# A change to a kernel

A Trainium2 kernel in Tile for eight cores. Each change is traced through the code before it is run; then its result is given, and at the end why.

## The inputs

From the reference program:

~~~python
kernel_name = 'mk_adaln_d1_jaxref_r4_11f3d8'
~~~

The reference program's inputs, by name, type and shape, before any split over the cores:

~~~text
L0_attn_hidden_states: bfloat16 [4, 1024, 512]
L0_attn_q_w: bfloat16 [512, 512]
L0_attn_q_b: bfloat16 [512]
L0_attn_k_w: bfloat16 [32, 512]
L0_attn_k_b: bfloat16 [32]
L0_attn_v_w: bfloat16 [32, 512]
L0_attn_v_b: bfloat16 [32]
L0_attn_o_w: bfloat16 [512, 512]
L0_attn_o_b: bfloat16 [512]
L0_ffn_SU_ug: bfloat16 [512]
L0_ffn_SU_dp: bfloat16 [2048]
L0_ffn_Wscale_ug: bfloat16 [4096]
L0_ffn_Wscale_dp: bfloat16 [512]
L0_ffn_W_up: bfloat16 [2048, 512]
L0_ffn_W_gate: bfloat16 [2048, 512]
L0_ffn_W_down: bfloat16 [512, 2048]
L0_c: bfloat16 [4, 512]
L0_wmod: bfloat16 [512, 3072]
~~~

## The kernel

This version passes the check below. Parts that the changes do not touch are left out, as marked.

~~~python
import math
from contextlib import ExitStack
from itertools import chain
import ml_dtypes
import numpy as np
import concourse.bass as bass
from concourse import mybir
from concourse.libnrt import ArmIdentity
from concourse.replica_groups import get_dma_mask_from_physical
BF = mybir.dt.bfloat16
F32 = mybir.dt.float32
AF = mybir.ActivationFunctionType
OP = mybir.AluOpType
AX = mybir.AxisListType
def input_shard_spec():
    ab = ("core_a", "core_b")
    abh = ("core_a", "core_b", "hbm")
    return {
        "L0_attn_hidden_states": (ab, None, None),
        "L0_wmod": (None, abh),
        "L0_ffn_W_up": (abh, None),
        "L0_ffn_W_gate": (abh, None),
        "L0_ffn_W_down": (abh, None),
    }
def _had(n):
    h = np.array([[1.0]])
    while h.shape[0] < n:
        h = np.block([[h, h], [h, -h]])
    return h
def _consts():
    ident = np.eye(128)
# ... lines 32 to 47 left out
def _flags():
    f = np.zeros((2, 128, 4))
    for p in range(2):
        for s in range(4):
            f[p, :, s] = 1.0 if (s % 2 == 1) == (p == 0) else 0.0
    return f.astype(ml_dtypes.bfloat16)
PLACE = {ArmIdentity(k, n=128).logical: ArmIdentity(k, n=128).pa for k in range(128)}
def _route(arm, rank):
    to = PLACE[arm.logical - arm.logical % 8 + rank]
    return to, get_dma_mask_from_physical(arm.pa.phys, to.phys)
def _arrivals(arm):
    first = arm.logical - arm.logical % 8
    return sum(bin(get_dma_mask_from_physical(PLACE[first + r].phys, PLACE[first].phys)).count("1") for r in range(1, 8))
RC_MIN, RC_MAX = 1e-30, 1e20
OWN = ([0, 3, 4, 7], [1, 2, 5, 6])
def kernel(tc, ins, outs):
    nc = tc.nc
    x_in = ins["L0_attn_hidden_states"]
    out = outs[0]
    pid = nc.partition_id()
    par = pid % 2
# ... lines 69 to 77 left out
    ):
        slow = []
        def mm(name, dtype=F32, shape=None):
            if slow:
                return PS.tile(shape or [128, 512], dtype, name=name, tag="ps")
            return PM.tile(shape or [128, 512], dtype, name=name, tag="mm")
        cst = P.tile([128, 640], BF, name="cst")
        ident = cst[:, 0:128]
# ... lines 86 to 89 left out
        crow = P.tile([4, 512], BF, name="crow")
        wm = P.tile([128, 4, 384], BF, name="wm")
        xo = P.tile([128, 4, 512], BF, name="xo")
        xt = P.tile([128, 4, 512], BF, name="xt", tag="txt")
        kvw = P.tile([64, 512], BF, name="kvw")
        qw = P.tile([128, 4, 512], BF, name="qw", tag="t4")
        NR = 65
        rows = P.tile([NR, 128], BF, name="rows")
        vbr = P.tile([1, 32], BF, name="vbr")
        flg = P.tile([128, 4], BF, name="flg")
        raw = P.tile([128, 3, 8, 128], BF, name="raw", tag="t6")
        ow = P.tile([128, 4, 512], BF, name="ow")
        modx = P.tile([128, 8, 8], F32, name="modx")
        wug = [P.tile([128, 8, 2, 4, 128], BF, name=f"wug{h}") for h in range(2)]
        wdn = P.tile([128, 8, 16, 64], BF, name="wdn")
        gat = [P.tile([128, 8, 512], BF, name=f"gat{s}") for s in range(3)]
        gat3 = [P.tile([128, 8, 256], BF, name=f"gat3{c}") for c in range(2)]
        cc = stack.enter_context(tc.collective(
            replica_groups=[list(range(8))],
            shared_outs=[modx[:], wug[0][:], wug[1][:], wdn[:]] + [g[:] for g in gat + gat3], sems=8))
        stack.enter_context(tc.manual_schedule(engines={
            mybir.EngineType.PE, mybir.EngineType.Activation, mybir.EngineType.DVE,
            mybir.EngineType.Pool, mybir.EngineType.SP}))
        ones = P.tile([128, 128], BF, name="ones")
        nc.vector.memset(ones[:], 1.0)
        warm = P.tile([128, 8], F32, name="warm")
        nc.scalar.activation(warm[:], ones[:, 0:8], AF.Tanh)
        mine_mod = P.tile([128, 8, 8], F32, name="mine_mod")
        nc.vector.memset(mine_mod[:], 0.0)
        vx = P.tile([128, 8, 33], BF, name="vx")
        vm = P.tile([128, 4, 33], BF, name="vm")
        nc.vector.memset(vx[:, :, 32:33], 1.0)
        mhalf = P.tile([128, 4], F32, name="mhalf")
        nc.vector.memset(mhalf[:], -0.5)
        own_t = [par, 3 - par, par + 4, 7 - par]
        oth_t = [1 - par, par + 2, 5 - par, par + 6]
        nc.sync.dma_start(out=crow[:], in_=ins["L0_c"][:, :])
        nc.sync.dma_start(out=cst[:], in_=cst_d[:, :])
        for s in range(4):
# ... lines 129 to 133 left out
        def raw_src(n):
            return ins[n][:, :].flatten().rearrange("(g q p) -> q g p", q=128, p=128)
# ... lines 136 to 142 left out
        nc.gpsimd.dma_start(out=rows[64:65, :].rearrange("o (g n) -> o g n", g=4),
                            in_=kb_row.unsqueeze(1).to_broadcast([1, 4, 32]))
        nc.sync.dma_start(out=vbr[:], in_=ins["L0_attn_v_b"].rearrange("(o n) -> o n", o=1))
        for s in range(4):
            nc.sync.dma_start(out=xt[:, s, :], in_=x_in[0, bass.ds(oth_t[s] * 128, 128), :])
# ... lines 148 to 153 left out
        class LN:
            def __init__(self, n):
                self.n = n
                self.mv = W.tile([128, 4, 2], F32, name="mv", bufs=3)
                self.rs = W.tile([128, 4], F32, name="rs", bufs=3)
                self.nm = W.tile([128, 4], F32, name="nm", bufs=3)
            def stat(self, i, src):
                st = W.tile([128, 6], F32, name="st", bufs=4)
                nc.vector.bn_stats(st[:], src)
                nc.vector.bn_aggr(self.mv[:, i, :], st[:])
            def root(self, a, b):
                ve = W.tile([128, 4], F32, name="ve", bufs=3)
                nc.vector.tensor_scalar(ve[:, a:b], self.mv[:, a:b, 1], 1e-5, 0.0, OP.add, OP.add)
                nc.gpsimd.tensor_tensor(out=self.rs[:, a:b], in0=ve[:, a:b], in1=mhalf[:, a:b], op=OP.pow)
            def neg(self, a, b):
                nc.vector.scalar_tensor_tensor(self.nm[:, a:b], self.mv[:, a:b, 0], -1.0, self.rs[:, a:b],
                                               OP.mult, OP.mult)
            def act(self, i, dst, src):
                nc.scalar.activation(dst, src, AF.Identity, bias=self.nm[:, i:i + 1], scale=self.rs[:, i:i + 1])
            def pool(self, i, dst, src):
                nc.gpsimd.tensor_scalar(dst, src, self.mv[:, i, 0:1], self.rs[:, i:i + 1], OP.subtract, OP.mult)
            def dve(self, i, dst, src):
                nc.vector.tensor_scalar(dst, src, self.mv[:, i, 0:1], self.rs[:, i:i + 1], OP.subtract, OP.mult)
        def heat(n):
            dum = mm("dum")
            for _ in range(n):
                nc.tensor.matmul(dum[:], ones[:], cst[:, 0:512], start=True, stop=True)
        mine_dn = P.tile([128, 16, 64], BF, name="mine_dn")
        mine_ug = [P.tile([128, 2, 4, 128], BF, name=f"mine_ug{h}") for h in range(2)]
        def prep_ug(h):
            s1s = []
            for i in range(2):
                p1 = mm("p1", shape=[128, 4, 128])
                for g in range(4):
                    nc.tensor.matmul(p1[:, g, :], raw[:, i, 4 * h + g, :], a4, start=True, stop=True)
                s1 = W.tile([128, 4, 4, 32], BF, name="s1")
                s1v, p1v = s1[:].rearrange("p c g i -> p g c i"), p1[:].rearrange("p g (c i) -> p g c i", c=4)
                if i == 0:
                    nc.scalar.copy(s1v, p1v)
                else:
                    nc.vector.tensor_copy(out=s1v, in_=p1v)
                s1s.append(s1)
                yield
            for i in range(2):
                p2 = mm("p2", shape=[128, 4, 128])
                nc.tensor.matmul(p2[:], h128, s1s[i][:], start=True, stop=True)
                nc.vector.tensor_tensor(out=mine_ug[h][:, i, :, :], in0=p2[:],
                                        in1=sus[:, 0:4].unsqueeze(2).to_broadcast([128, 4, 128]), op=OP.mult)
                if i == 0:
                    yield
            inc = cc.remote_dma_broadcast_einops(
                wug[h][:].rearrange("p r a c n -> p r (a c n)"), mine_ug[h][:].rearrange("p a c n -> p (a c n)"),
                remote_sem=cc.sems[1 + h], repeat="R p f -> S p R f")
            cc.wait_inc(cc.sems[1 + h], inc, acquire=[wug[h][:]])
            yield
        def prep_dn():
            s1s = []
            for g4 in range(2):
                p1 = mm("p1", shape=[128, 4, 128])
                for g in range(4):
                    nc.tensor.matmul(p1[:, g, :], raw[:, 2, 4 * g4 + g, :], a16, start=True, stop=True)
                s1 = W.tile([128, 4, 128], BF, name="s1")
                nc.vector.tensor_copy(out=s1[:], in_=p1[:])
                s1s.append(s1)
                yield
            for g4 in range(2):
                p3 = mm("p3", shape=[128, 4, 16, 8])
                nc.tensor.matmul(p3[:], h128, s1s[g4][:], start=True, stop=True)
                nc.vector.tensor_tensor(
                    out=mine_dn[:].rearrange("p c (g d) -> p g c d", d=8)[:, 4 * g4:4 * g4 + 4, :, :],
                    in0=p3[:],
                    in1=sus[:, 4:20].unsqueeze(1).unsqueeze(3).to_broadcast([128, 4, 16, 8]), op=OP.mult)
                if g4 == 0:
                    yield
            inc = cc.remote_dma_broadcast_einops(
                wdn[:].rearrange("p r c n -> p r (c n)"), mine_dn[:].rearrange("p c n -> p (c n)"),
                remote_sem=cc.sems[3], repeat="R p f -> S p R f")
            cc.wait_inc(cc.sems[3], inc, acquire=[wdn[:]])
            yield
        qT = P.tile([128, 4, 512], BF, name="qT")
        kT = P.tile([128, 1024], BF, name="kT")
        kTz = P.tile([128, 4, 1024], BF, name="kTz")
        nc.vector.memset(kTz[:], 0.0)
        def xn_t(half, ss, pts=None):
            pts = pts or [PS.tile([128, 2, 512], BF, name="pth", tag="ps") if half == 0 else mm("pth", BF, [128, 2, 512])
                          for _ in range(2)]
            for s in ss:
                for c in range(4):
                    nc.tensor.transpose(pts[c // 2][:, c % 2, 128 * s:128 * s + 128],
                                        xn[:, 4 * half + s, 128 * c:128 * c + 128], ident)
            return pts
        def h_evac(half, pts, act, c0=0, c1=512):
            for ch in range(4):
                dst, src = hT[:, ch, 512 * half + c0:512 * half + c1], pts[ch // 2][:, ch % 2, c0:c1]
                if (ch < 2) == act:
                    if act:
                        nc.scalar.activation(dst, src, AF.Identity, bias=modc[:, SA + ch:SA + ch + 1],
                                             scale=modc[:, CA + ch:CA + ch + 1])
                    else:
                        nc.vector.tensor_scalar(dst, src, modc[:, CA + ch:CA + ch + 1],
                                                modc[:, SA + ch:SA + ch + 1], OP.mult, OP.add)
        def k_proj(c0, c1):
            cs = slice(c0, c1)
            pkk = PA.tile([128, c1 - c0], F32, name="pkk", tag="pa")
            for k in range(4):
                nc.tensor.matmul(pkk[:], kwT[:, k, :, :], hT[:, k, cs], start=(k == 0), stop=(k == 3))
            nc.vector.tensor_scalar(kT[:, cs], pkk[:], cols[:, KB:KB + 1], 0.0, OP.add, OP.add)
            yield
            for g in range(4):
                nc.vector.tensor_copy(out=kTz[32 * g:32 * g + 32, g, cs], in_=kT[32 * g:32 * g + 32, cs])
            yield
        def v_proj(half):
            pv = PA.tile([128, 4, 32], F32, name="pv", tag="pa")
            for s in range(4):
                for k in range(4):
                    t0 = 512 * half + 128 * s
                    nc.tensor.matmul(pv[:, s, :], hT[:, k, t0:t0 + 128], vwT[:, k, :], start=(k == 0), stop=(k == 3))
            nc.vector.tensor_tensor(out=vx[:, 4 * half:4 * half + 4, 0:32], in0=pv[:],
                                    in1=vbb[:].unsqueeze(1).to_broadcast([128, 4, 32]), op=OP.add)
        def q_proj(c0):
            for f in range(4):
                pq = mm("pq", shape=[128, 256])
                for k in range(4):
                    nc.tensor.matmul(pq[:], qwT[:, k, 128 * f:128 * f + 128], hT[:, k, c0:c0 + 256],
                                     start=(k == 0), stop=(k == 3))
                if f % 2 or c0:
                    nc.vector.tensor_scalar(qT[:, f, c0:c0 + 256], pq[:], cols[:, f:f + 1], 0.0, OP.add, OP.add)
                else:
                    nc.scalar.activation(qT[:, f, c0:c0 + 256], pq[:], AF.Identity, bias=cols[:, f:f + 1], scale=1.0)
                if f % 2:
                    yield
        gob = P.tile([128, 512], BF, name="gob")
        gb = P.tile([128, 512], F32, name="gb")
        woT = P.tile([128, 4, 512], BF, name="woT", tag="t4")
        xr = P.tile([128, 4, 512], BF, name="xr")
        def row_bcast(e, dst):
            dgs = []
            for o in range(4):
                dg = W.tile([128, 128], BF, name="dg", bufs=4)
                nc.gpsimd.tensor_scalar(dg[:], ident, brow[:, e, o:o + 1], 0.0, OP.mult, OP.add)
                dgs.append(dg)
            yield
            pb = mm("pb")
            for o in range(4):
                nc.tensor.matmul(pb[:, 128 * o:128 * o + 128], ones[:], dgs[o][:], start=True, stop=True)
            nc.vector.tensor_copy(out=dst[:], in_=pb[:])
            yield
        def xr_steps():
            for s in range(4):
                nc.gpsimd.tensor_tensor(out=xr[:, s, :], in0=xo[:, s, :], in1=gob[:], op=OP.add)
                yield
        def wo_steps():
            for o in range(4):
                nc.gpsimd.tensor_scalar(ow[:, o, :], ow[:, o, :], gates[:, 0, o:o + 1], 0.0, OP.mult, OP.add)
            yield
            for k in range(4):
                pt = mm("pto", BF, [128, 1024])
                for o in range(4):
                    nc.tensor.transpose(pt[:, 128 * o:128 * o + 128], ow[:, o, 128 * k:128 * k + 128], ident)
                nc.vector.tensor_copy(out=woT[:, k, :], in_=pt[:, 0:512])
                yield
        gates = P.tile([128, 2, 4], F32, name="gates")
        sgh = P.tile([128, 16], F32, name="sgh")
        wprod = P.tile([128, 16], F32, name="wprod")
        brow = P.tile([128, 2, 4], F32, name="brow")
        modc = P.tile([128, 24], F32, name="modc")
        SA, CA, GA, SB, CB, GB = (4 * v for v in range(6))
        QB, SUG, SDP, OB, WSD, WSU, WSG, KB = 0, 4, 8, 24, 28, 32, 48, 64
# ... lines 322 to 324 left out
        cth = P.tile([128, 4, 4], F32, name="cth")
        nc.scalar.activation(cth[:], pcT[:], AF.Tanh, scale=0.5)
        csT = P.tile([128, 4, 4, 2], BF, name="csT")
# ... lines 328 to 330 left out
        xn = P.tile([128, 8, 512], BF, name="xn", tag="t8a")
        hT = P.tile([128, 4, 1024], BF, name="hT", tag="t8b")
        lo, lt = LN(4), LN(4)
        lo.stat(0, xo[:, 0, :])
        lo.stat(1, xo[:, 1, :])
        lo.root(0, 2)
# ... lines 337 to 345 left out
        inc = cc.remote_dma_broadcast_einops(modx[:], mine_mod[:], remote_sem=cc.sems[0],
                                             rearrange="R p S f -> S p R f")
        cc.wait_inc(cc.sems[0], inc, acquire=[modx[:]])
        lo.dve(0, xn[:, 0, :], xo[:, 0, :])
        lo.dve(1, xn[:, 1, :], xo[:, 1, :])
        lo.dve(2, xn[:, 2, :], xo[:, 2, :])
        lo.dve(3, xn[:, 3, :], xo[:, 3, :])
        qwT = P.tile([128, 4, 512], BF, name="qwT")
        kwT = P.tile([128, 4, 4, 32], BF, name="kwT")
        vwT = P.tile([128, 4, 32], BF, name="vwT")
        def qw_t(k, act):
            pt = mm("ptq", BF, [128, 1024])
            for o in range(4):
                nc.tensor.transpose(pt[:, 128 * o:128 * o + 128], qw[:, o, 128 * k:128 * k + 128], ident)
            if act:
                nc.scalar.copy(qwT[:, k, :], pt[:, 0:512])
            else:
                nc.vector.tensor_copy(out=qwT[:, k, :], in_=pt[:, 0:512])
# ... lines 364 to 366 left out
        cols = P.tile([128, NR], F32, name="cols")
        pvb = PA.tile([128, 32], F32, name="pvb", tag="pa")
        nc.tensor.matmul(pvb[:], ones[0:1, :], vbr[:], start=True, stop=True)
        vbb = P.tile([128, 32], F32, name="vbb")
        nc.vector.tensor_copy(out=cols[:], in_=prow[:, 0:NR])
        nc.vector.tensor_copy(out=vbb[:], in_=pvb[:])
        qw_t(0, True)
        pts = xn_t(0, range(0, 2))
        qw_t(1, True)
        pk = mm("pk", BF, [128, 1024])
        for k in range(4):
            nc.tensor.transpose(pk[:, 64 * k:64 * k + 64], kvw[:, 128 * k:128 * k + 128], ident[0:64, 0:64])
        pkv = pk[:, 0:256].rearrange("p (k t f) -> p k t f", k=4, t=2)
        nc.scalar.copy(kwT[:], pkv[:, :, 0, :].unsqueeze(2).to_broadcast([128, 4, 4, 32]))
        nc.scalar.copy(vwT[:], pkv[:, :, 1, :])
        xn_t(0, range(2, 4), pts)
        lt.stat(0, xt[:, 0, :])
        nc.vector.tensor_copy(out=modc[:].rearrange("p (r j) -> p r j", j=3), in_=modx[:, :, 0:3])
        for v in (CA, CB):
            nc.vector.tensor_scalar(modc[:, v:v + 4], modc[:, v:v + 4], 1.0, 0.0, OP.add, OP.add)
        h_evac(0, pts, True, 0, 256)
        h_evac(0, pts, False, 0, 256)
        qw_t(2, False)
        qw_t(3, False)
        h_evac(0, pts, True, 256, 512)
        h_evac(0, pts, False, 256, 512)
        sus = P.tile([128, 20], F32, name="sus")
        nc.vector.tensor_scalar(sus[:, 0:4], cols[:, SUG:SUG + 4], 1.0 / math.sqrt(512.0), 0.0, OP.mult, OP.add)
        nc.vector.tensor_scalar(sus[:, 4:20], cols[:, SDP:SDP + 16], 1.0 / math.sqrt(2048.0), 0.0, OP.mult, OP.add)
        G = nc.gpsimd
        for e, v in enumerate((GA, GB)):
            sg = W.tile([128, 4], F32, name="sg4")
            G.tensor_scalar(sg[:], modc[:, v:v + 4], 0.0, 0.0, OP.is_ge, OP.add)
            mg = W.tile([128, 4], F32, name="mg4")
            G.tensor_scalar(mg[:], modc[:, v:v + 4], 0.25, 0.0, OP.max, OP.add)
            ml = W.tile([128, 4], F32, name="ml4")
# ... lines 403 to 408 left out
        ug0, ug1, pdn, wo = prep_ug(0), prep_ug(1), prep_dn(), wo_steps()
        ro, rb, xrs = row_bcast(0, gob), row_bcast(1, gb), xr_steps()
        for _ in k_proj(0, 256):
            pass
        for _ in q_proj(0):
            pass
        next(ro)
        for s in range(1, 4):
            lt.stat(s, xt[:, s, :])
            if s % 2:
                lt.root(s - 1, s + 1)
        for s in range(4):
            lt.dve(s, xn[:, 4 + s, :], xt[:, s, :])
        def kv_other():
            v_proj(0)
            yield
            pts = xn_t(1, range(4))
            yield
            h_evac(1, pts, True)
            h_evac(1, pts, False)
            yield
            kp = k_proj(512, 1024)
            next(kp)
            yield
            next(kp)
            yield
        def kv_rest():
            v_proj(1)
            yield
            nc.gpsimd.tensor_tensor(out=vm[:], in0=vx[:, 4:8, :],
                                    in1=flg[:].unsqueeze(2).to_broadcast([128, 4, 33]), op=OP.mult)
            nc.vector.tensor_scalar(sgh[:], cols[:, WSG:WSG + 16], 0.5, 0.0, OP.mult, OP.add)
            nc.vector.tensor_tensor(out=wprod[:], in0=sgh[:], in1=cols[:, WSU:WSU + 16], op=OP.mult)
            yield
        scale = 1.0 / math.sqrt(32.0)
        t8a = P.tile([128, 2, 4, 512], BF, name="t8a", tag="t8a")
        attn = t8a[:, 0, :, :]
        xn2 = t8a[:, 1, :, :]
        x1 = P.tile([128, 4, 512], BF, name="x1", tag="t8b")
        units = []
        for s in range(4):
            for gp in range(2):
                blocks = [("o", s), ("t", s)] + [(w, j) for j in range(s) for w in ("o", "t")]
                for b, (kind, j) in enumerate(blocks):
                    units.append((s, gp, kind, j, b == 0, b == len(blocks) - 1))
        EARLY = 6
        order = [0, 2, 4, 6, 8, 10, 1, 3, 5, 7, 9, 11] + list(range(12, len(units)))
        pTe = P.tile([128, EARLY, 8, 128], BF, name="pTe", tag="t16")
        avo = [0, 1, 2, 3, 4, 6, 5, 7, 8, 10, 9, 11] + list(range(12, len(units)))
        for i, un in enumerate(units):
            if un[4] and i >= 12:
                avo[i], avo[i + 1] = i + 1, i
        avpos = {u: (units[i][4], units[i][5]) for i, u in enumerate(avo)}
        avs = {7: [0], 8: [1], 9: [2, 3], 10: [4, 6, 5], 11: [7], 12: [8, 10, 9], 13: [11]}
        for i in range(12, len(units)):
            avs.setdefault(i + 2, []).append(avo[i])
        qTs_of = []
        def q_swap():
            qTs_of.append(P.tile([128, 4, 256], BF, name="qTs", tag="txt"))
            for a in (0, 64):
                nc.gpsimd.tensor_copy(out=qTs_of[0][a:a + 64, :, :], in_=qT[64 - a:128 - a, :, 256:512])
                yield
        ps_of, pt_of, pa_of = {}, {}, {}
        rcs = P.tile([128, 8, 8, 1], F32, name="rcs")
        def qk(i):
            s, gp, kind, j, first, last = units[i]
            ps = PS.tile([128, 2, 4, 128], F32, name="ps", tag="ps")
            kc = 128 * j + (512 if kind == "t" else 0)
            for u in range(2):
                g = 2 * gp + u
                if s or kind == "o":
                    nc.tensor.matmul(ps[:, u, :, :], kTz[:, g, kc:kc + 128], qT[:, :, 128 * s:128 * s + 128],
                                     start=True, stop=True)
                else:
                    r = 32 * g
                    nc.tensor.matmul(ps[:, u, :, :], kT[r:r + 32, kc:kc + 128],
                                     qT[r:r + 32, :, 128 * s:128 * s + 128], start=True, stop=True)
            ps_of[i] = ps
        def qk4(a):
            for i in (a, a + 1):
                ps_of[i] = PS.tile([128, 2, 4, 128], F32, name="ps", tag="ps")
            for i in (a, a + 1):
                s, gp, kind, j, first, last = units[i]
                kc = 128 * j + (512 if kind == "t" else 0)
                for u in range(2):
                    if i == a:
                        r, q = 64 * gp + 32 * u, qT[:, :, 128 * s:128 * s + 128]
                    else:
                        r, q = 64 * (1 - gp) + 32 * u, qTs_of[0][:, :, 128 * (s - 2):128 * (s - 2) + 128]
                    nc.tensor.matmul(ps_of[i][:, u, :, :], kT[r:r + 32, kc:kc + 128], q[r:r + 32],
                                     start=True, stop=True)
        def ex(i):
            s, gp, kind, j, first, last = units[i]
            if order.index(i) < EARLY:
                pT = pTe[:, order.index(i), :, :]
            else:
                pT = W.tile([128, 8, 128], BF, name="pT", bufs=5)
            nc.scalar.activation(pT[:], ps_of.pop(i)[:].rearrange("p u f q -> p (u f) q"), AF.Exp, scale=scale)
            if kind == "o" and j == s:
                nc.gpsimd.affine_select(out=pT[:], in_=pT[:], pattern=[[0, 8], [1, 128]], compare_op=OP.is_ge,
                                        fill=0.0, base=0, channel_multiplier=-1)
            pt_of[i] = pT
        def av(i):
            s, gp, kind, j, first, last = units[i]
            first, last = avpos[i]
            if first:
                pa_of[0] = PA.tile([128, 8, 33], F32, name="pa", tag="pa")
            pa, pT = pa_of[0], pt_of.pop(i)
            v = vx[:, j, :] if kind == "o" else (vm[:, j, :] if j == s else vx[:, 4 + j, :])
            for e in range(8):
                nc.tensor.matmul(pa[:, e, :], pT[:, e, :], v, start=(first and e == 0), stop=(last and e == 7),
                                 skip_group_check=True)
            if last:
                rc = rcs[:, 2 * s + gp, :, :]
                nc.vector.reciprocal(rc, pa[:, :, 32:33])
                for u in range(2):
                    nc.vector.tensor_tensor(
                        out=attn[:, s, :].rearrange("p (f g d) -> p g f d", g=4, d=32)[:, 2 * gp + u],
                        in0=pa[:, 4 * u:4 * u + 4, 0:32],
                        in1=rc[:, 4 * u:4 * u + 4, :].to_broadcast([128, 4, 32]), op=OP.mult)
        good = P.tile([1, 1], mybir.dt.int32, name="good")
        def range_check():
            ge = P.tile([128, 64], F32, name="ge")
# ... lines 532 to 534 left out
            cnt = P.tile([128, 1], F32, name="cnt")
            nc.vector.tensor_reduce(out=cnt[:], in_=ge[:], axis=AX.X, op=OP.add)
            cntb = P.tile([128, 1], BF, name="cntb")
# ... lines 538 to 543 left out
        def slow_attention():
            cau = P.tile([128, 128], F32, name="cau")
# ... lines 546 to 548 left out
            flb = P.tile([128, 4], F32, name="flb")
            nc.vector.tensor_scalar(flb[:], flg[:], -1.0, 1e30, OP.add, OP.mult)
            for s in range(4):
                n = 128 * (s + 1)
                for h in range(16):
                    f, r = h // 4, 32 * (h % 4)
                    sc = P.tile([128, 2, 512], F32, name="sc", tag="t6")
                    for t in range(2):
                        px = mm("px")
                        nc.tensor.matmul(px[:, 0:n], qT[r:r + 32, f, 128 * s:128 * s + 128],
                                         kT[r:r + 32, 512 * t:512 * t + n], start=True, stop=True)
# ... lines 560 to 566 left out
                    mx = W.tile([128, 1], F32, name="mx")
                    nc.vector.tensor_reduce(out=mx[:], in_=sc[:, :, 0:n], axis=AX.XY, op=OP.max)
                    nc.vector.tensor_scalar(mx[:], mx[:], -scale, 0.0, OP.mult, OP.add)
                    pq = W.tile([128, 2, 512], BF, name="pq2", bufs=1)
# ... lines 571 to 575 left out
                    pT = W.tile([128, 8, 128], BF, name="pT", bufs=5)
# ... lines 577 to 579 left out
                    for j in range(s + 1):
                        for t in range(2):
                            nc.tensor.matmul(pa[:, 0:33], pT[:, 4 * t + j, :], vx[:, 4 * t + j, :],
                                             start=(j == 0 and t == 0), stop=(j == s and t == 1))
                    rx = W.tile([128, 1], F32, name="rx")
                    nc.vector.reciprocal(rx[:], pa[:, 32:33])
                    nc.vector.tensor_scalar(attn[:, s, 32 * h:32 * h + 32], pa[:, 0:32], rx[:], 0.0, OP.mult, OP.add)
        h2Ta = P.tile([128, 2, 4, 256], BF, name="h2Ta")
        def o_steps(s):
            pt = mm("pta", BF, [128, 1024])
            for k in range(4):
                nc.tensor.transpose(pt[:, 128 * k:128 * k + 128], attn[:, s, 128 * k:128 * k + 128], ident)
            aT = W.tile([128, 4, 128], BF, name="aT")
            nc.vector.tensor_copy(out=aT[:].rearrange("p k q -> p (k q)"), in_=pt[:, 0:512])
            yield
            po = mm("po")
            for k in range(4):
                nc.tensor.matmul(po[:], aT[:, k, :], woT[:, k, :], start=(k == 0), stop=(k == 3))
            nc.vector.tensor_tensor(out=x1[:, s, :], in0=po[:], in1=xr[:, s, :], op=OP.add)
            l = LN(1)
            l.stat(0, x1[:, s, :])
            l.root(0, 1)
            yield
            l.dve(0, xn2[:, s, :], x1[:, s, :])
            yield
            pt = mm("pt2", BF, [128, 4, 128])
            for k in range(4):
                nc.tensor.transpose(pt[:, k, :], xn2[:, s, 128 * k:128 * k + 128], ident)
            yield
            for k in range(4):
                nc.vector.tensor_scalar(h2Ta[:, s // 2, k, 128 * (s % 2):128 * (s % 2) + 128], pt[:, k, :],
                                        modc[:, CB + k:CB + k + 1], modc[:, SB + k:SB + k + 1], OP.mult, OP.add)
            yield
        gTa_of = []
        def gta(half, m, c0, c1):
            if not gTa_of:
                gTa_of.append(P.tile([128, 2, 16, 256], BF, name="gTa", tag="t16"))
            return gTa_of[0][:, half, m, c0:c1]
        def up_steps(half, c0=0, c1=256):
            n = c1 - c0
            for mi in range(16):
                r, hf = mi % 8, mi // 8
                m = 2 * r + hf
                if half and mi % 5 < 2:
                    pf = PS.tile([128, 2, n], F32, name="pfs", tag="ps")
                else:
                    pf = mm("pf", shape=[128, 2, n])
                for a in (1, 0):
                    for k in range(4):
                        nc.tensor.matmul(pf[:, a, :], wug[hf][:, r, a, k, :], h2Ta[:, half, k, c0:c1],
                                         start=(k == 0), stop=(k == 3))
                th = W.tile([128, n], F32, name="th", bufs=3)
                nc.scalar.activation(th[:], pf[:, 1, :], AF.Tanh, scale=sgh[:, m:m + 1])
                z = W.tile([128, n], BF, name="z", bufs=3)
                nc.vector.scalar_tensor_tensor(z[:], th[:], 1.0, pf[:, 1, :], OP.add, OP.mult)
                nc.vector.scalar_tensor_tensor(gta(half, m, c0, c1), pf[:, 0, :], wprod[:, m:m + 1], z[:],
                                               OP.mult, OP.mult)
                yield
        pd_of = {}
        def down(s):
            if not slow:
                pd_of[s] = mm("pd")
            for c in range(16):
                nc.tensor.matmul(pd_of[s][:], gta(s // 2, c, 128 * (s % 2), 128 * (s % 2) + 128), wdn[:, :, c, :],
                                 start=(c == 0), stop=(c == 15))
        def final(s):
            fin = gat[s][:, 0, :]
            nc.vector.tensor_tensor(out=fin, in0=pd_of[s][:], in1=gb[:], op=OP.mult)
            nc.vector.tensor_tensor(out=fin, in0=fin, in1=x1[:, s, :], op=OP.add)
        def store(dst, s, a, b):
            for p in range(2):
                t = OWN[p][s]
                nc.sync.dma_start(
                    out=out[:, 128 * t:128 * t + 128, a:b].rearrange("b p d -> p b d"),
                    in_=dst[:].rearrange("q (b t) d -> q t b d", t=2)[:, p, :, :])
        def gather(sem, parts):
            for arm in tc.SwitchCoreId([mybir.EngineType.Pool, mybir.EngineType.SP], n=128):
                rank = arm.logical % 8
                if rank:
                    to, mask = _route(arm, 0)
                    for dst, *_ in parts:
                        cc.remote_dma(dst[:, rank, :], dst[:, 0, :], remote_sem=cc.sems[sem], pid=to.pnc,
                                      routing_id=to.rid, dma_engine_mask=mask)
                else:
                    cc.wait_inc(cc.sems[sem], len(parts) * _arrivals(arm), acquire=[p[0][:, 1:8, :] for p in parts])
                    for part in parts:
                        store(*part)
# ... lines 667 to 669 left out
        ko, kv, qs, q2 = kv_other(), kv_rest(), q_swap(), q_proj(256)
        kb = k_proj(256, 512)
        plan = {
            1: [ko], 2: [ko], 3: [ko], 4: [ko, q2], 5: [ko, kv, kv, q2, kb], 6: [kb, wo, ug0], 7: [ug0, qs], 8: [ro, qs],
            9: [ug0, xrs], 10: [ug0, wo, xrs], 11: [wo, wo, o[0], xrs], 12: [wo, ug1, xrs], 13: [o[0]],
            14: [o[1], ug1], 15: [o[1]], 16: [o[0], ug1], 17: [o[0], o[0], o[1], ug1],
            19: [o[1], o[1]], 22: [pdn], 23: [pdn], 24: [pdn], 25: [pdn], 27: [rb], 30: [rb],
# ... lines 677 to 682 left out
        PAIR = 18
        def fill(rate):
            fill.acc += rate
            while fill.acc >= 1:
                next(ups, None)
                fill.acc -= 1
        fill.acc = 0.0
# ... lines 690 to 698 left out
        qk4(PAIR)
# ... lines 700 to 715 left out
        for _ in ups:
# ... lines 717 to 720 left out
        E = mybir.EngineType
# ... lines 722 to 744 left out
        for _ in up_steps(1, 0, 128):
# ... lines 746 to 749 left out
        for _ in up_steps(1, 128, 256):
            pass
        for h in range(2):
            pd = PS.tile([128, 256], F32, name="pdh", tag="ps")
# ... lines 754 to 761 left out
~~~

## The check

Each version is built for the chip and then run in the instruction-level simulator with its race detector on. The run must end, and the outputs must be finite and agree with the reference within bounds. A version can fail by a data race, a semaphore race, a deadlock, NaN or inf, wrong values, a read of memory that it has not written, or a refusal by the build. The simulator fills memory that was never written with NaN and refuses most reads of bytes that still belong to an earlier tile. Tile gives a tile its slot at its first write; tiles of one tag take their slots in the order in which the code first writes them, while other ready work may be reordered; a deadlock over slots is found when the kernel is built.

## Change 1, to the kernel above

~~~diff
--- before.py
+++ after.py
@@ -90,7 +90,6 @@
         crow = P.tile([4, 512], BF, name="crow")
         wm = P.tile([128, 4, 384], BF, name="wm")
         xo = P.tile([128, 4, 512], BF, name="xo")
-        xt = P.tile([128, 4, 512], BF, name="xt", tag="txt")
         kvw = P.tile([64, 512], BF, name="kvw")
         qw = P.tile([128, 4, 512], BF, name="qw", tag="t4")
         NR = 65
@@ -104,9 +103,13 @@
         wdn = P.tile([128, 8, 16, 64], BF, name="wdn")
         gat = [P.tile([128, 8, 512], BF, name=f"gat{s}") for s in range(3)]
         gat3 = [P.tile([128, 8, 256], BF, name=f"gat3{c}") for c in range(2)]
+        kTt = [P.tile([128, 512], BF, name=f"kT{t}") for t in range(2)]
+        kTzt = [P.tile([128, 4, 512], BF, name=f"kTz{t}") for t in range(2)]
+        vxt = [P.tile([128, 4, 33], BF, name=f"vx{t}") for t in range(2)]
         cc = stack.enter_context(tc.collective(
             replica_groups=[list(range(8))],
-            shared_outs=[modx[:], wug[0][:], wug[1][:], wdn[:]] + [g[:] for g in gat + gat3], sems=8))
+            shared_outs=[modx[:], wug[0][:], wug[1][:], wdn[:], kTt[1][:], kTzt[1][:], vxt[1][:]]
+            + [g[:] for g in gat + gat3], sems=10))
         stack.enter_context(tc.manual_schedule(engines={
             mybir.EngineType.PE, mybir.EngineType.Activation, mybir.EngineType.DVE,
             mybir.EngineType.Pool, mybir.EngineType.SP}))
@@ -116,13 +119,11 @@
         nc.scalar.activation(warm[:], ones[:, 0:8], AF.Tanh)
         mine_mod = P.tile([128, 8, 8], F32, name="mine_mod")
         nc.vector.memset(mine_mod[:], 0.0)
-        vx = P.tile([128, 8, 33], BF, name="vx")
         vm = P.tile([128, 4, 33], BF, name="vm")
-        nc.vector.memset(vx[:, :, 32:33], 1.0)
+        nc.vector.memset(vxt[0][:, :, 32:33], 1.0)
         mhalf = P.tile([128, 4], F32, name="mhalf")
         nc.vector.memset(mhalf[:], -0.5)
         own_t = [par, 3 - par, par + 4, 7 - par]
-        oth_t = [1 - par, par + 2, 5 - par, par + 6]
         nc.sync.dma_start(out=crow[:], in_=ins["L0_c"][:, :])
         nc.sync.dma_start(out=cst[:], in_=cst_d[:, :])
         for s in range(4):
@@ -143,8 +144,6 @@
         nc.gpsimd.dma_start(out=rows[64:65, :].rearrange("o (g n) -> o g n", g=4),
                             in_=kb_row.unsqueeze(1).to_broadcast([1, 4, 32]))
         nc.sync.dma_start(out=vbr[:], in_=ins["L0_attn_v_b"].rearrange("(o n) -> o n", o=1))
-        for s in range(4):
-            nc.sync.dma_start(out=xt[:, s, :], in_=x_in[0, bass.ds(oth_t[s] * 128, 128), :])
         for h in range(2):
             for i, n in enumerate(("L0_ffn_W_up", "L0_ffn_W_gate")):
                 nc.sync.dma_start(out=raw[:, i, 4 * h:4 * h + 4, :], in_=raw_src(n)[:, 4 * h:4 * h + 4, :])
@@ -231,20 +230,18 @@
             cc.wait_inc(cc.sems[3], inc, acquire=[wdn[:]])
             yield
         qT = P.tile([128, 4, 512], BF, name="qT")
-        kT = P.tile([128, 1024], BF, name="kT")
-        kTz = P.tile([128, 4, 1024], BF, name="kTz")
-        nc.vector.memset(kTz[:], 0.0)
-        def xn_t(half, ss, pts=None):
-            pts = pts or [PS.tile([128, 2, 512], BF, name="pth", tag="ps") if half == 0 else mm("pth", BF, [128, 2, 512])
-                          for _ in range(2)]
+        nc.vector.memset(kTzt[1][:], 0.0)
+        nc.vector.memset(kTzt[0][:], 0.0)
+        def xn_t(ss, pts=None):
+            pts = pts or [PS.tile([128, 2, 512], BF, name="pth", tag="ps") for _ in range(2)]
             for s in ss:
                 for c in range(4):
                     nc.tensor.transpose(pts[c // 2][:, c % 2, 128 * s:128 * s + 128],
-                                        xn[:, 4 * half + s, 128 * c:128 * c + 128], ident)
+                                        xn[:, s, 128 * c:128 * c + 128], ident)
             return pts
-        def h_evac(half, pts, act, c0=0, c1=512):
+        def h_evac(pts, act, c0, c1):
             for ch in range(4):
-                dst, src = hT[:, ch, 512 * half + c0:512 * half + c1], pts[ch // 2][:, ch % 2, c0:c1]
+                dst, src = hT[:, ch, c0:c1], pts[ch // 2][:, ch % 2, c0:c1]
                 if (ch < 2) == act:
                     if act:
                         nc.scalar.activation(dst, src, AF.Identity, bias=modc[:, SA + ch:SA + ch + 1],
@@ -252,24 +249,36 @@
                     else:
                         nc.vector.tensor_scalar(dst, src, modc[:, CA + ch:CA + ch + 1],
                                                 modc[:, SA + ch:SA + ch + 1], OP.mult, OP.add)
-        def k_proj(c0, c1):
-            cs = slice(c0, c1)
-            pkk = PA.tile([128, c1 - c0], F32, name="pkk", tag="pa")
-            for k in range(4):
-                nc.tensor.matmul(pkk[:], kwT[:, k, :, :], hT[:, k, cs], start=(k == 0), stop=(k == 3))
-            nc.vector.tensor_scalar(kT[:, cs], pkk[:], cols[:, KB:KB + 1], 0.0, OP.add, OP.add)
-            yield
-            for g in range(4):
-                nc.vector.tensor_copy(out=kTz[32 * g:32 * g + 32, g, cs], in_=kT[32 * g:32 * g + 32, cs])
-            yield
-        def v_proj(half):
-            pv = PA.tile([128, 4, 32], F32, name="pv", tag="pa")
+        def k_proj():
+            pkk = PA.tile([128, 512], F32, name="pkk", tag="pa")
+            for c0 in (0, 256):
+                cs = slice(c0, c0 + 256)
+                for k in range(4):
+                    nc.tensor.matmul(pkk[:, cs], kwT[:, k, :, :], hT[:, k, cs], start=(k == 0), stop=(k == 3))
+                if c0:
+                    nc.scalar.activation(kTt[0][:, cs], pkk[:, cs], AF.Identity, bias=cols[:, KB:KB + 1], scale=1.0)
+                else:
+                    nc.vector.tensor_scalar(kTt[0][:, cs], pkk[:, cs], cols[:, KB:KB + 1], 0.0, OP.add, OP.add)
+        def to_sibling(sem, pairs):
+            for arm in tc.SwitchCoreId([mybir.EngineType.Pool], n=128):
+                to, mask = _route(arm, arm.logical % 8 ^ 1)
+                for d, a in pairs:
+                    cc.remote_dma(d, a, remote_sem=cc.sems[sem], pid=to.pnc, routing_id=to.rid, dma_engine_mask=mask)
+                inc = len(pairs) * bin(mask).count("1")
+            return inc
+        def v_proj():
+            pv = mm("pv", shape=[128, 4, 32])
             for s in range(4):
                 for k in range(4):
-                    t0 = 512 * half + 128 * s
-                    nc.tensor.matmul(pv[:, s, :], hT[:, k, t0:t0 + 128], vwT[:, k, :], start=(k == 0), stop=(k == 3))
-            nc.vector.tensor_tensor(out=vx[:, 4 * half:4 * half + 4, 0:32], in0=pv[:],
+                    nc.tensor.matmul(pv[:, s, :], hT[:, k, 128 * s:128 * s + 128], vwT[:, k, :],
+                                     start=(k == 0), stop=(k == 3))
+            nc.vector.tensor_tensor(out=vxt[0][:, :, 0:32], in0=pv[:],
                                     in1=vbb[:].unsqueeze(1).to_broadcast([128, 4, 32]), op=OP.add)
+        def kz():
+            for g in range(4):
+                nc.vector.tensor_copy(out=kTzt[0][32 * g:32 * g + 32, g, :], in_=kTt[0][32 * g:32 * g + 32, :])
+                if g % 2:
+                    yield
         def q_proj(c0):
             for f in range(4):
                 pq = mm("pq", shape=[128, 256])
@@ -328,9 +337,9 @@
         nc.vector.scalar_tensor_tensor(csT[:], cth[:].unsqueeze(3).to_broadcast([128, 4, 4, 2]), 1.0,
                                        pcT[:].unsqueeze(3).to_broadcast([128, 4, 4, 2]), OP.add, OP.mult)
         heat(8)
-        xn = P.tile([128, 8, 512], BF, name="xn", tag="t8a")
-        hT = P.tile([128, 4, 1024], BF, name="hT", tag="t8b")
-        lo, lt = LN(4), LN(4)
+        xn = P.tile([128, 4, 512], BF, name="xn", tag="t8a")
+        hT = P.tile([128, 4, 512], BF, name="hT", tag="t8b")
+        lo = LN(4)
         lo.stat(0, xo[:, 0, :])
         lo.stat(1, xo[:, 1, :])
         lo.root(0, 2)
@@ -371,7 +380,7 @@
         nc.vector.tensor_copy(out=cols[:], in_=prow[:, 0:NR])
         nc.vector.tensor_copy(out=vbb[:], in_=pvb[:])
         qw_t(0, True)
-        pts = xn_t(0, range(0, 2))
+        pts = xn_t(range(0, 2))
         qw_t(1, True)
         pk = mm("pk", BF, [128, 1024])
         for k in range(4):
@@ -379,17 +388,16 @@
         pkv = pk[:, 0:256].rearrange("p (k t f) -> p k t f", k=4, t=2)
         nc.scalar.copy(kwT[:], pkv[:, :, 0, :].unsqueeze(2).to_broadcast([128, 4, 4, 32]))
         nc.scalar.copy(vwT[:], pkv[:, :, 1, :])
-        xn_t(0, range(2, 4), pts)
-        lt.stat(0, xt[:, 0, :])
+        xn_t(range(2, 4), pts)
         nc.vector.tensor_copy(out=modc[:].rearrange("p (r j) -> p r j", j=3), in_=modx[:, :, 0:3])
         for v in (CA, CB):
             nc.vector.tensor_scalar(modc[:, v:v + 4], modc[:, v:v + 4], 1.0, 0.0, OP.add, OP.add)
-        h_evac(0, pts, True, 0, 256)
-        h_evac(0, pts, False, 0, 256)
+        for c in (0, 256):
+            h_evac(pts, True, c, c + 256)
+            h_evac(pts, False, c, c + 256)
         qw_t(2, False)
         qw_t(3, False)
-        h_evac(0, pts, True, 256, 512)
-        h_evac(0, pts, False, 256, 512)
+        k_proj()
         sus = P.tile([128, 20], F32, name="sus")
         nc.vector.tensor_scalar(sus[:, 0:4], cols[:, SUG:SUG + 4], 1.0 / math.sqrt(512.0), 0.0, OP.mult, OP.add)
         nc.vector.tensor_scalar(sus[:, 4:20], cols[:, SDP:SDP + 16], 1.0 / math.sqrt(2048.0), 0.0, OP.mult, OP.add)
@@ -408,37 +416,19 @@
         G.tensor_tensor(out=brow[:, 1, :], in0=gates[:, 1, :], in1=cols[:, WSD:WSD + 4], op=OP.mult)
         ug0, ug1, pdn, wo = prep_ug(0), prep_ug(1), prep_dn(), wo_steps()
         ro, rb, xrs = row_bcast(0, gob), row_bcast(1, gb), xr_steps()
-        for _ in k_proj(0, 256):
-            pass
+        inc = to_sibling(8, [(kTt[1][:], kTt[0][:])] + [
+            (kTzt[1][32 * g:32 * g + 32, g, :], kTt[0][32 * g:32 * g + 32, :]) for g in range(4)])
+        cc.wait_inc(cc.sems[8], inc, acquire=[kTt[1][:], kTzt[1][:]])
         for _ in q_proj(0):
             pass
-        next(ro)
-        for s in range(1, 4):
-            lt.stat(s, xt[:, s, :])
-            if s % 2:
-                lt.root(s - 1, s + 1)
-        for s in range(4):
-            lt.dve(s, xn[:, 4 + s, :], xt[:, s, :])
-        def kv_other():
-            v_proj(0)
-            yield
-            pts = xn_t(1, range(4))
-            yield
-            h_evac(1, pts, True)
-            h_evac(1, pts, False)
-            yield
-            kp = k_proj(512, 1024)
-            next(kp)
-            yield
-            next(kp)
-            yield
-        def kv_rest():
-            v_proj(1)
-            yield
-            nc.gpsimd.tensor_tensor(out=vm[:], in0=vx[:, 4:8, :],
+        v_proj()
+        cc.wait_inc(cc.sems[9], to_sibling(9, [(vxt[1][:], vxt[0][:])]), acquire=[vxt[1][:]])
+        nc.vector.tensor_scalar(sgh[:], cols[:, WSG:WSG + 16], 0.5, 0.0, OP.mult, OP.add)
+        nc.vector.tensor_tensor(out=wprod[:], in0=sgh[:], in1=cols[:, WSU:WSU + 16], op=OP.mult)
+        kzs = kz()
+        def vms():
+            nc.gpsimd.tensor_tensor(out=vm[:], in0=vxt[1][:],
                                     in1=flg[:].unsqueeze(2).to_broadcast([128, 4, 33]), op=OP.mult)
-            nc.vector.tensor_scalar(sgh[:], cols[:, WSG:WSG + 16], 0.5, 0.0, OP.mult, OP.add)
-            nc.vector.tensor_tensor(out=wprod[:], in0=sgh[:], in1=cols[:, WSU:WSU + 16], op=OP.mult)
             yield
         scale = 1.0 / math.sqrt(32.0)
         t8a = P.tile([128, 2, 4, 512], BF, name="t8a", tag="t8a")
@@ -451,20 +441,19 @@
                 blocks = [("o", s), ("t", s)] + [(w, j) for j in range(s) for w in ("o", "t")]
                 for b, (kind, j) in enumerate(blocks):
                     units.append((s, gp, kind, j, b == 0, b == len(blocks) - 1))
-        EARLY = 6
-        order = [0, 2, 4, 6, 8, 10, 1, 3, 5, 7, 9, 11] + list(range(12, len(units)))
-        pTe = P.tile([128, EARLY, 8, 128], BF, name="pTe", tag="t16")
-        avo = [0, 1, 2, 3, 4, 6, 5, 7, 8, 10, 9, 11] + list(range(12, len(units)))
+        order = [0, 2, 1, 3] + list(range(4, len(units)))
+        avo = list(range(len(units)))
         for i, un in enumerate(units):
-            if un[4] and i >= 12:
+            if un[4] and i >= 4:
                 avo[i], avo[i + 1] = i + 1, i
         avpos = {u: (units[i][4], units[i][5]) for i, u in enumerate(avo)}
-        avs = {7: [0], 8: [1], 9: [2, 3], 10: [4, 6, 5], 11: [7], 12: [8, 10, 9], 13: [11]}
-        for i in range(12, len(units)):
+        avs = {4: [0], 5: [1, 2]}
+        avs[6] = [3]
+        for i in range(4, len(units)):
             avs.setdefault(i + 2, []).append(avo[i])
         qTs_of = []
         def q_swap():
-            qTs_of.append(P.tile([128, 4, 256], BF, name="qTs", tag="txt"))
+            qTs_of.append(P.tile([128, 4, 256], BF, name="qTs"))
             for a in (0, 64):
                 nc.gpsimd.tensor_copy(out=qTs_of[0][a:a + 64, :, :], in_=qT[64 - a:128 - a, :, 256:512])
                 yield
@@ -473,15 +462,15 @@
         def qk(i):
             s, gp, kind, j, first, last = units[i]
             ps = PS.tile([128, 2, 4, 128], F32, name="ps", tag="ps")
-            kc = 128 * j + (512 if kind == "t" else 0)
+            t, kc = int(kind == "t"), 128 * j
             for u in range(2):
                 g = 2 * gp + u
-                if s or kind == "o":
-                    nc.tensor.matmul(ps[:, u, :, :], kTz[:, g, kc:kc + 128], qT[:, :, 128 * s:128 * s + 128],
+                if s:
+                    nc.tensor.matmul(ps[:, u, :, :], kTzt[t][:, g, kc:kc + 128], qT[:, :, 128 * s:128 * s + 128],
                                      start=True, stop=True)
                 else:
                     r = 32 * g
-                    nc.tensor.matmul(ps[:, u, :, :], kT[r:r + 32, kc:kc + 128],
+                    nc.tensor.matmul(ps[:, u, :, :], kTt[t][r:r + 32, kc:kc + 128],
                                      qT[r:r + 32, :, 128 * s:128 * s + 128], start=True, stop=True)
             ps_of[i] = ps
         def qk4(a):
@@ -489,20 +478,17 @@
                 ps_of[i] = PS.tile([128, 2, 4, 128], F32, name="ps", tag="ps")
             for i in (a, a + 1):
                 s, gp, kind, j, first, last = units[i]
-                kc = 128 * j + (512 if kind == "t" else 0)
+                t, kc = int(kind == "t"), 128 * j
                 for u in range(2):
                     if i == a:
                         r, q = 64 * gp + 32 * u, qT[:, :, 128 * s:128 * s + 128]
                     else:
                         r, q = 64 * (1 - gp) + 32 * u, qTs_of[0][:, :, 128 * (s - 2):128 * (s - 2) + 128]
-                    nc.tensor.matmul(ps_of[i][:, u, :, :], kT[r:r + 32, kc:kc + 128], q[r:r + 32],
+                    nc.tensor.matmul(ps_of[i][:, u, :, :], kTt[t][r:r + 32, kc:kc + 128], q[r:r + 32],
                                      start=True, stop=True)
         def ex(i):
             s, gp, kind, j, first, last = units[i]
-            if order.index(i) < EARLY:
-                pT = pTe[:, order.index(i), :, :]
-            else:
-                pT = W.tile([128, 8, 128], BF, name="pT", bufs=5)
+            pT = W.tile([128, 8, 128], BF, name="pT", bufs=5)
             nc.scalar.activation(pT[:], ps_of.pop(i)[:].rearrange("p u f q -> p (u f) q"), AF.Exp, scale=scale)
             if kind == "o" and j == s:
                 nc.gpsimd.affine_select(out=pT[:], in_=pT[:], pattern=[[0, 8], [1, 128]], compare_op=OP.is_ge,
@@ -514,7 +500,7 @@
             if first:
                 pa_of[0] = PA.tile([128, 8, 33], F32, name="pa", tag="pa")
             pa, pT = pa_of[0], pt_of.pop(i)
-            v = vx[:, j, :] if kind == "o" else (vm[:, j, :] if j == s else vx[:, 4 + j, :])
+            v = vxt[0][:, j, :] if kind == "o" else (vm[:, j, :] if j == s else vxt[1][:, j, :])
             for e in range(8):
                 nc.tensor.matmul(pa[:, e, :], pT[:, e, :], v, start=(first and e == 0), stop=(last and e == 7),
                                  skip_group_check=True)
@@ -556,7 +542,7 @@
                     for t in range(2):
                         px = mm("px")
                         nc.tensor.matmul(px[:, 0:n], qT[r:r + 32, f, 128 * s:128 * s + 128],
-                                         kT[r:r + 32, 512 * t:512 * t + n], start=True, stop=True)
+                                         kTt[t][r:r + 32, 0:n], start=True, stop=True)
                         if s:
                             nc.vector.tensor_copy(out=sc[:, t, 0:n - 128], in_=px[:, 0:n - 128])
                         if t == 0:
@@ -579,7 +565,7 @@
                     pa = mm("pax")
                     for j in range(s + 1):
                         for t in range(2):
-                            nc.tensor.matmul(pa[:, 0:33], pT[:, 4 * t + j, :], vx[:, 4 * t + j, :],
+                            nc.tensor.matmul(pa[:, 0:33], pT[:, 4 * t + j, :], vxt[t][:, j, :],
                                              start=(j == 0 and t == 0), stop=(j == s and t == 1))
                     rx = W.tile([128, 1], F32, name="rx")
                     nc.vector.reciprocal(rx[:], pa[:, 32:33])
@@ -613,7 +599,7 @@
         gTa_of = []
         def gta(half, m, c0, c1):
             if not gTa_of:
-                gTa_of.append(P.tile([128, 2, 16, 256], BF, name="gTa", tag="t16"))
+                gTa_of.append(P.tile([128, 2, 16, 256], BF, name="gTa"))
             return gTa_of[0][:, half, m, c0:c1]
         def up_steps(half, c0=0, c1=256):
             n = c1 - c0
@@ -667,20 +653,19 @@
         osteps = [o_steps(s) for s in range(4)]
         ups = chain(up_steps(0, 0, 128), up_steps(0, 128, 256))
         o = osteps
-        ko, kv, qs, q2 = kv_other(), kv_rest(), q_swap(), q_proj(256)
-        kb = k_proj(256, 512)
+        vmg, qs, q2 = vms(), q_swap(), q_proj(256)
         plan = {
-            1: [ko], 2: [ko], 3: [ko], 4: [ko, q2], 5: [ko, kv, kv, q2, kb], 6: [kb, wo, ug0], 7: [ug0, qs], 8: [ro, qs],
-            9: [ug0, xrs], 10: [ug0, wo, xrs], 11: [wo, wo, o[0], xrs], 12: [wo, ug1, xrs], 13: [o[0]],
-            14: [o[1], ug1], 15: [o[1]], 16: [o[0], ug1], 17: [o[0], o[0], o[1], ug1],
-            19: [o[1], o[1]], 22: [pdn], 23: [pdn], 24: [pdn], 25: [pdn], 27: [rb], 30: [rb],
+            0: [ug0, kzs], 1: [ug0, kzs, ro], 2: [ug0, vmg], 3: [ug0, ro, wo], 4: [wo, wo, xrs], 5: [wo, q2], 6: [wo, q2, xrs],
+            7: [o[0], qs], 8: [ug1, qs], 9: [o[0], ug1], 10: [xrs], 11: [o[0], ug1], 12: [o[0], xrs],
+            13: [o[0], ug1], 14: [], 15: [o[1]], 16: [pdn], 17: [o[1]],
+            19: [o[1], pdn], 20: [o[1]], 21: [o[1], pdn], 23: [pdn], 24: [rb], 25: [rb],
             26: [o[2]], 28: [o[2]], 31: [o[2]], 33: [o[2], o[2]],
         }
         n = len(units)
         qk(order[0])
         qk(order[1])
         ex(order[0])
-        PAIR = 18
+        PAIR, FILL = 18, 14
         def fill(rate):
             fill.acc += rate
             while fill.acc >= 1:
@@ -696,6 +681,8 @@
                 av(e)
             for g in plan.get(i, []):
                 next(g, None)
+            if i >= FILL:
+                fill(1)
         qk4(PAIR)
         for i in range(PAIR, n, 2):
             ex(i)
~~~

### Trace

1. Hunks in order.
 - `xt` (tag "txt") goes.
 - `kTt`, `kTzt`, `vxt` come, index 0 own and 1 sibling. The `[1]` tiles join `shared_outs`, and `sems` goes from 8 to 10.
 - The ones column moves to `vxt[0]`; `oth_t` and the `xt` loads go.
 - The zero memsets move to `kTzt[1]`, `kTzt[0]`.
 - `xn_t`, `h_evac`, `k_proj`, `v_proj` cover 512 own rows; `pkk` takes one full bank; `pv` moves to tag "mm".
 - `to_sibling` and `kz` are new.
 - `xn` and `hT` halve; `lt` goes.
 - The exchanges use sems 8 and 9.
 - `pTe` goes, `order`/`avo`/`avs` change, and `qTs` and `gTa` lose their tags.
 - `qk`, `qk4`, `av` and the slow path are re-indexed.
 - `plan` is rewritten, with a new key 0; `fill(1)` runs from i=14.

2. Is the sibling the right core? For `par` = 0, `own_t` = [0,3,4,7]; the removed `oth_t` was [1,2,5,6], which is `own_t` for `par` = 1. `store` splits ranks as `(b t)` with t=2 and uses `OWN[p]`, so ranks 2b and 2b+1 share a batch. `arm.logical % 8 ^ 1` parses as `(arm.logical % 8) ^ 1`, the same pair. Tile s of the sibling is therefore the old `oth_t[s]`, and `flg` keeps its meaning.

3. Who writes `kTzt[1]`? `nc.vector.memset(kTzt[1][:], 0.0)` runs locally, then four remote DMAs write the diagonal blocks, partitions 32g to 32g+31 at index g. Could the sibling's DMA land before the local memset? The sender's `kTt[0]` comes from `hT`, scaled by `modc`, copied from `modx`, which is acquired after `cc.wait_inc(cc.sems[0], inc, acquire=[modx[:]])` for all eight ranks. The receiver's own `modx` contribution follows its DVE write of `csT`, which is behind the memset in the DVE queue. The Trainium skill calls the Vector queue strict FIFO, but says its DRAIN is not a data-visibility fence for a following read. The path here adds a semaphore from later DVE work through PE to the broadcast, not a bare same-engine read. The producer lines of `mine_mod` are left out, though its input is the modulation built from `csT`. The order holds on the printed chain.

4. `kTt[1]` and `vxt[1]` have no local writer. The transfer of `vxt[0][:]` carries column 32, set by `nc.vector.memset(vxt[0][:, :, 32:33], 1.0)`, and columns 0 to 31, written by `v_proj`. Both precede the send, so the whole 4×33 arrives. The sources are not rewritten later.

5. Semaphore counts. Sem 8 carries five DMAs and one wait for 5×popcount(mask); sem 9 carries one DMA. Indices 8 and 9 fit in `sems=10`. Could `inc` be wrong, since it keeps only the last arm's mask? It requires equal popcounts over all sibling pairs, in both directions. Every arm uses the same kind of neighbour, rank XOR 1, but the masks themselves are not printed. This stays a small risk. No wait on a partial count exists, so increments of different DMAs cannot satisfy it early. Each core sends before its wait, so no cross-core cycle forms.

6. `k_proj`: `pkk` is 512 fp32 = 2 KiB, one bank. The second `start` clears the bits of the whole bank, but the first group has already stopped, and only bits are cleared. The DVE read of columns 0:256 and the PE write of 256:512 share the bank; Tile's bank tracking serialises them. The ACT operand reads PSUM and writes bf16 to SBUF with an fp32 pointer bias, which is legal.

7. Row tiles in `qk` for s=0, now for kind "o" as well: u=0 and u=1 use rows 32g in different row groups. The Trainium skill's page on PSUM warns of row tiles in one bank; `ps[:, u]` is 4×128 fp32 = 2 KiB, so each u has its own bank. A reused slot waits for the `Exp` that read it.

8. The loop before `PAIR`, lines 690 to 695, is left out. The passing version reads `kT` columns 512.. for unit 1 at position 6, after `ko`'s fourth step at plan key 4, so `qk` looks only one position ahead: qk(order[i+1]) at i. Does i=0 occur? The new key 0 holds one step each of `ug0` and `kzs`; both need all their steps (4 and 2). The hidden lines do not settle the starting value. The pre-loop calls suit either a loop from 1 or a guarded loop from 0.

9. `kzs` at 0 and 1 completes `kTzt[0]`; unit 4, position 4, is queried at i=3. `vmg` at 2 precedes the first use of `vm`, av(1) at 5. `q2` at 5 and 6 fills `qT` 256:512 before `qs` at 7 and 8 and before unit 12 at i=11.

10. `pT` has five slots and `pTe` is gone. With ex(order[i]) at i, positions 0 to 4 are live at i=4: five. av(0) frees one; at i=5 position 5 takes it and av(1), av(2) free two; at 6 av(3) and av(5) follow. Five suffice. If `ex` ran one further ahead it would stall for av(0), whose PE predecessors do not need that `ex`, so no cycle.

11. av order: key 4 [0], 5 [1,2], 6 [3,5], 7 [4]. `avpos` marks first and last by position, so unit 5 starts its group and unit 4 continues it. attn s=0 is finished at 6, before o[0] at 7. s=1 finishes at 13, before o[1] at 15.

12. Generator counts. `ug0` takes 0,1,2,3 and `ug1` 8,9,11,13: four each. `pdn` has 16,19,21,23. `wo` has 3,4,4,5,6, five. `ro` at 1 and 3 precedes `xrs` at 4,6,10,12. o[0] has 7,9,11,12,13 and o[1] 15,17,19,20,21, five each. xr[0] at 4 precedes o[0]'s addition at 9; xr[1] at 6 precedes 17.

13. Tags: `x1` first writes slot t8b at 9, after `hT`'s last read in `q2` at 6. `t8a` follows the last `xn_t`; `woT` follows `qw_t(3)`. `pt2` now holds an "mm" slot from 12 to 13 and from 20 to 21; its reader is first in both lists. Other "mm" tiles are drained in the step that fills them.

14. `fill(1)` at 14 to 17 makes four up steps, mi 0 to 3, reading `wug[0]` (sent at 3) and `h2Ta[:, 0, :, 0:128]` (written at 13). Columns 128:256 begin at step 16, after o[1] at 21 unless the hidden rate exceeds about six per pair. `gTa` has its own 16 KiB in place of t16; xt's 4 KiB goes and `qTs` takes 2 KiB; t8b shrinks by 4 KiB. No growth.

15. Slow path: `kTt[t][r:r + 32, 0:n]` and `vxt[t][:, j, :]` match the old offsets. The riskiest new access is the remote write into `kTzt[1]` beside its local memset, closed by the sems[0] wait on `modx`. The remaining doubts are the loop's first index and uniform masks, neither shown as a fault. The forecast is a pass.

Verdict before the run: it passes the check (chance of passing: 73 in 100).

### Result

The version passed the check.

## Why change 1 passed

A near version read memory that it had not written, or went out of bounds:

~~~text
concourse.bass_interp.WorkerFailure: Worker process crashed during simulation: 1 (exit code 1), 2 (exit code 1), 3 (exit code 1), 4 (exit code 1), 5 (exit code 1), 6 (exit code 1), 7 (exit code 1), 8 (exit code 1)
Worker 1 raised RuntimeError: Attempt to read data for sbuf tensor woT_190 (id: 43) accessed memory that's potentially conflicting with
- qw_121 (line 94, id: 11)
(The other workers' errors are in this exception's `raised`, and on stderr.)
~~~

From that version to this one:

~~~diff
--- before.py
+++ after.py
@@ -656,5 +656,5 @@
         vmg, qs, q2 = vms(), q_swap(), q_proj(256)
         plan = {
-            0: [ug0, kzs], 1: [ug0, kzs, ro], 2: [ug0, vmg], 3: [ug0, ro, wo], 4: [wo, xrs], 5: [wo, q2], 6: [wo, q2, xrs],
+            0: [ug0, kzs], 1: [ug0, kzs, ro], 2: [ug0, vmg], 3: [ug0, ro, wo], 4: [wo, wo, xrs], 5: [wo, q2], 6: [wo, q2, xrs],
             7: [o[0], qs], 8: [ug1, qs], 9: [o[0], ug1], 10: [xrs], 11: [o[0], ug1], 12: [o[0], xrs],
             13: [o[0], ug1], 14: [], 15: [o[1]], 16: [pdn], 17: [o[1]],
~~~

The easiest place to break is the hand count in `plan`. `wo_steps` needs five `next` calls: one scales `ow`, then one per `k` fills `woT[:, k, :]`. The second step of `o[0]`, at key 9, multiplies by `woT[:, k, :]` for all four `k`. The passing line 4, `[wo, wo, xrs]`, puts `wo` at 3, 4, 4, 5 and 6, so `woT[:, 3, :]` is written before key 9.

The near version differs only there: `4: [wo, xrs]`. Its four calls stop after `woT[:, 2, :]`, and no printed key up to 9 holds another. `woT` and `qw` share tag "t4", so the bytes of the unwritten quarter still belong to `qw`. The message names exactly that pair, `woT_190` against `qw_121`. That the reader is the `o[0]` matmul at key 9 is likely; the message names no instruction.

The deciding rule comes from the code (yields against calls) and from the check's stated refusal to read an earlier tile's bytes. Before the change, `wo` stood at 6, 10, 11, 11 and 12, ahead of the second `o[0]` step at 13.

The exchange passed too: the send of `kTt[0]` follows `modx`, which needs every core's contribution. That each local memset of `kTzt[1]` comes first is inferred, because the lines that lead from `csT` to `mine_mod` are left out.

On a chip. No chip run of this version is shown, and a pass in the simulator leaves that open.

The trace in hindsight. The forecast was right. Step 12 decided it: it counted `wo` as "3,4,4,5,6, five", which is the margin the near version lost. It did not say that `o[0]` at 9 needs all four quarters of `woT`.

Step 13 is false in "Other "mm" tiles are drained in the step that fills them": `pd_of[s] = mm("pd")` is filled in `down` and read in `final`.

Step 8's "`qk` looks only one position ahead" and step 14's "six per pair" rest on left-out loop lines, and step 5's equal masks on masks not printed. Step 3's "The order holds on the printed chain" is too strong: the chain passes through the producer lines of `mine_mod`, which step 3 itself says are left out. The pass settles, for the simulator, that key 0 runs: without it `kzs` would get one of two steps and `ug0` three of four. It also shows no fault from the mask counts.

To carry over. When a generator's steps are handed out by a hand-written schedule, count its yields against its calls before the key where the first consumer reads the whole tile, above all when that tile shares a tag with an earlier one.
